# A change to a kernel

A Trainium2 kernel in raw Bass. Each change is traced through the code before it is run; then its result is given, and at the end why.

## The inputs

The reference program's inputs, by name, type and shape:

~~~text
x: float32 [12500, 32]
src: int32 [400000]
dst: int32 [400000]
edge_attr_16: float32 [400000, 16]
edge_attr_32: float32 [400000, 32]
L0_gnn_w1a: float32 [48, 96]
L0_gnn_b1a: float32 [96]
L0_gnn_w1b: float32 [96, 96]
L0_gnn_b1b: float32 [96]
L0_gnn_w2a: float32 [128, 48]
L0_gnn_b2a: float32 [48]
L0_gnn_w2b: float32 [48, 32]
L0_gnn_b2b: float32 [32]
L1_gnn_eps: float32 [1]
~~~

## The kernel

This version passes the check below. Parts that the changes do not touch are left out, as marked.

~~~python
from collections import namedtuple
from contextlib import ExitStack
import concourse.bass as bass
from concourse import mybir
P = 128
WINDOW = 48
WINDOW_SHARE_BITS = 16
WINDOW_SHARE = -(-(1 << WINDOW_SHARE_BITS) // WINDOW)
TILES = 5
CHUNK = TILES * P
SLOTS = 5
ROW_PAD = SLOTS
# ... lines 13 to 24 left out
Pick = namedtuple("Pick", "slot tile row place")
# ... lines 26 to 30 left out
BATCH_SLOTS = ((0, 1), (2, 3), (4,))
# ... lines 32 to 35 left out
def odd(turn):
    return turn.offset % 2
# ... lines 38 to 46 left out
def since(homes, n):
    count = len(homes)
    for back in range(1, count + 1):
        if homes[(n - back) % count] == homes[n]:
            return back
def gnn_kernel(nc, x, src_cols, src_picks, dst_cols, dst_rows, edge16, edge32, w1a, b1a, w1b_t, b1b,
               w2a, b2a, w2b, b2b, eps, out):
    N, D = x.shape
    EDGE_ROWS = edge16.shape[1]
    D_EDGE = EDGE_ROWS // TILES
    PICK_ROW = P - D
    CHUNKS = edge16.shape[0]
    H1 = b1a.shape[0]
    H2 = b2a.shape[0]
    NP = 125
    BLOCKS = N // NP
    ITERS = CHUNKS // SLOTS
    SUMS = H1 + 1
    H2C = H2 + 1
    R_PAD = 64
    PSUM_COLS = 512
    LN_BLOCKS = 20
    LN_STEPS = BLOCKS // LN_BLOCKS
    GROUP = P // D
    GROUPS = BLOCKS // GROUP
    STEP_GROUPS = LN_BLOCKS // GROUP
    ROW_SLOTS = 4
    BATCH = 4
    BATCHES = BLOCKS // BATCH
    PAIRS = BATCH // 2
    AHEAD = 3
    PIECES = BLOCKS // PIECE
    HIGH_BITS = 12
    SUMMANDS = 2 * D + 2
    OUT_PARTS = 5
    LATE_ENDS = (20, 40, 60, 80, 92, 100)
    PLACES = ITERS * PICK_ROWS
    SUM_COLS = max(N + 2 * WINDOW, P * BLOCKS)
    WIDES = 3
    SPLIT_ROWS = (slice(0, 112), slice(112, NP))
    assert ITERS == NP and 2 * D <= SUMS
    assert NP * BLOCKS == N and ITERS * SLOTS == CHUNKS and LN_BLOCKS * LN_STEPS == BLOCKS
# ... lines 89 to 94 stand in the diff
    projected_rows = nc.dram_tensor("projected_rows", [N, H1], F32, kind="Internal").ap()
    hidden_rows = nc.dram_tensor("hidden_rows", [N, D], F32, kind="Internal").ap()
    base_rows = nc.dram_tensor("base_rows", [ITERS, ROW_PAD], I32, kind="Internal").ap()
    base_line = nc.dram_tensor("base_line", [ITERS, SLOTS], F32, kind="Internal").ap()
    owner_rows = nc.dram_tensor("owner_rows", [ITERS, PICK_ROWS, P], F32, kind="Internal").ap()
    assert ROW_PAD == SLOTS
    far_rows = nc.dram_tensor("far_rows", [ITERS, ROW_PAD], I32, kind="Internal").ap()
    with ExitStack() as ctx:
        def sb(name, shape, dt=F32, scope=None):
            return (scope or ctx).enter_context(nc.sbuf_tensor(name, shape, dt))
        def sem(name):
            return ctx.enter_context(nc.semaphore(name))
        nodes = sb("nodes", [P, BLOCKS, D])
        hidden = sb("hidden", [P, BLOCKS, D])
        part_high = sb("part_high", [P, BLOCKS * D], F32R)
        part_low = sb("part_low", [P, BLOCKS * D], F32R)
        stats = sb("stats", [P, 4, BLOCKS])
        sums = sb("sums", [P, SUM_COLS])
        w_edge = sb("w_edge", [P, TILES, H1])
        w1b_ext_t = sb("w1b_ext_t", [P, SUMS])
        w2a_low = sb("w2a_low", [P, H2])
        w_mean = sb("w_mean", [P, P])
        w_out = sb("w_out", [P, GROUP, D])
        bias_self = sb("bias_self", [P, H2])
        eps_col = sb("eps_col", [P, 1])
        one_eps = sb("one_eps", [P, 1])
        ln_eps = sb("ln_eps", [P, 1])
        zero_col = sb("zero_col", [P, 1])
        ident = sb("ident", [P, P])
        window_i = sb("window_i", [P, WINDOW], I32)
        window_f = sb("window_f", [P, WINDOW])
        piece_i = sb("piece_i", [P, PIECES], I32)
        minus_piece = sb("minus_piece", [P, PIECES])
        sources = sb("sources", [P, CHUNKS, TILES], I32)
        destinations = sb("destinations", [P, CHUNKS, TILES], I32)
        offsets = destinations[:, :, :].bitcast(F32)
        places = sb("places", [P, ITERS, PICK_ROWS])
        low = sb("low", [P, SLOTS])
        high = sb("high", [P, SLOTS])
        low_i = sb("low_i", [P, ROW_PAD], I32)
        far_i = sb("far_i", [P, ROW_PAD], I32)
        far_n = sb("far_n", [P, ROW_PAD], I32)
# ... lines 137 to 158 left out
        bank = [ctx.enter_context(nc.psum_tensor(f"bank{k}", [P, PSUM_COLS], F32)) for k in range(8)]
# ... lines 160 to 183 left out
        SCRATCH_ROWS = SCRATCH_EDGES + SLOTS * CHUNK
        SCRATCH = SCRATCH_ROWS + 5 * PLACES
        assert SCRATCH <= SUM_COLS
        sources_by_iter = sources[:, :, :].rearrange("p (i k) t -> p i k t", k=SLOTS)
        by_iter = sums[:, SCRATCH_EDGES:SCRATCH_ROWS].bitcast(I32).rearrange("p (s e) -> p s e", e=CHUNK)
        def carve(n):
            first = SCRATCH_ROWS + n * PLACES
            return sums[:, first:first + PLACES]
# ... lines 192 to 194 left out
        FIRST_CODES = 4
        def move_rows(engine, to, of, done):
            for rows in SPLIT_ROWS:
                engine.dma_start(to(rows), of(rows)).then_inc(done, 16)
        ROWS_MOVED = 16 * len(SPLIT_ROWS)
        def rows_of_batch(picks, b):
            rows = [pick.row for pick in picks if pick.slot in BATCH_SLOTS[b]]
            return slice(min(rows), max(rows) + 1)
# ... lines 203 to 213 left out
        def centre(dve, step, s, blocks_of=ln_blocks):
            b = blocks_of(step)
            mean, total = stats[0:NP, 0, b], stats[0:NP, 1, b]
            nc.vector.tensor_reduce(total, nodes[0:NP, b, :], AX.X, ALU.add).then_inc(s["totals"], 1)
            dve.wait_ge(s["totals"], step + 1)
            nc.vector.tensor_scalar(mean, total, 1.0 / D, None, ALU.mult).then_inc(s["averaged"], 1)
# ... lines 220 to 222 left out
        def add_squares(dve, squares, step, s, blocks_of=ln_blocks):
            dve.wait_ge(s["squared"], step + 1)
            b = blocks_of(step)
            nc.vector.tensor_reduce(stats[0:NP, 1, b], squares[0:NP, 0:b.stop - b.start, :], AX.X,
                                    ALU.add).then_inc(s["spreads"], 1)
# ... lines 228 to 251 left out
        def segments(blocks):
            for j in range(PIECES):
                piece = piece_blocks(j)
                first, last = max(piece.start, blocks.start), min(piece.stop, blocks.stop)
                if first < last:
                    yield j, slice(first - piece.start, last - piece.start), slice(first - blocks.start, last - blocks.start)
# ... lines 258 to 269 left out
        def subtract_high(engine, blocks, high, p):
            for j, of_piece, of_step in segments(blocks):
                whole_blocks = slice(blocks.start + of_step.start, blocks.start + of_step.stop)
                last = engine.tensor_tensor(piece_of(part_low, j)[:, :, of_piece].rearrange("p f b -> p b f"),
# ... lines 274 to 283 left out
        def gathered_rows(k, row):
            flat = gathered[k][:, :, :].rearrange("p t n -> p (t n)")[:, 0:TILES * row]
            return flat.rearrange("p (t n) -> p t n", n=row)
# ... lines 287 to 290 left out
        def borrowed_steps(flat, s):
            return flat[:, s * LN_BLOCKS * D:(s + 1) * LN_BLOCKS * D].rearrange("p (b f) -> p b f", f=D)
        def prepare(scope):
# ... lines 294 to 337 left out
            def copy_projected(copy, on, g, done):
# ... lines 339 to 341 left out
                copy(projected[0:NP, g % ROW_SLOTS, :, :],
                     bank[2 + g % 2][0:NP, 0:GROUP * H1].rearrange("p (j n) -> p j n", n=H1)).then_inc(done, 1)
            with nc.Block() as block:
                @block.sync
                def _(sp):
                    def load_nodes(step):
                        move_rows(sp, lambda rows: nodes[rows, ln_blocks(step), :],
                                  lambda rows: x_view[rows, ln_blocks(step), :], x_in[step])
# ... lines 350 to 361 left out
                    for g in range(GROUPS):
                        done, count = moved(g)
                        sp.wait_ge(done, count)
                        move_rows(sp, lambda rows: projected_view[rows, g * GROUP:(g + 1) * GROUP, :],
                                  lambda rows: projected[rows, g % ROW_SLOTS, :, :], rows_out[g % ROW_SLOTS])
                        if g % STEP_GROUPS == 2:
                            k = g // STEP_GROUPS
                            move_rows(sp, lambda rows: by_iter[rows, k, :], lambda rows: dst_rows[rows, k, :], rows_in)
                        if g == TURN_CODES_AFTER + 1:
                            sp.wait_ge(codes_copied, 2)
                            move_rows(sp, lambda rows: owner_rows[rows, :, :], lambda rows: owner_in[rows, :, :],
# ... lines 373 to 376 left out
                def _(act):
                    def copy_turned(g):
# ... lines 379 to 381 left out
                        nc.scalar.copy(hidden_t[:, g % 2, 0:NP], bank[g % 2][:, 0:NP]).then_inc(turned_copied, 1)
                    def copy_self(g):
                        act.wait_ge(self_products, g + 1)
                        nc.scalar.copy(self_part[0:NP, g * GROUP:(g + 1) * GROUP, :],
                                       bank[4 + g % 2][0:NP, 0:GROUP * H2].rearrange("p (j n) -> p j n", n=H2)
# ... lines 387 to 399 left out
                    for step in range(LN_STEPS):
                        ahead = step + LEAD
                        for n, g in enumerate(groups_of(step)):
# ... lines 403 to 413 left out
                            if g == TURN_CODES_AFTER:
                                act.wait_ge(codes_turned, 2)
                                nc.scalar.copy(owner_in[0:ITERS, 0:FIRST_CODES, :].rearrange("p r e -> p (r e)"),
                                               bank[6][0:ITERS, 0:FIRST_CODES * P]).then_inc(codes_copied, 1)
                                nc.scalar.copy(owner_in[0:ITERS, FIRST_CODES:PICK_ROWS, :].rearrange("p r e -> p (r e)"),
                                               bank[7][0:ITERS, 0:(PICK_ROWS - FIRST_CODES) * P]
# ... lines 420 to 427 left out
                def _(pool):
# ... lines 429 to 437 left out
                    nc.gpsimd.iota(window_i[:, :], pattern=[[1, WINDOW]], base=0,
# ... lines 439 to 455 left out
                def _(pe):
                    pe.wait_ge(ident_ready, 1)
                    def turn(g):
# ... lines 459 to 461 left out
                        nc.tensor.transpose(bank[g % 2][:, 0:NP],
# ... lines 463 to 465 left out
                    for g in range(GROUPS):
# ... lines 467 to 474 left out
                        nc.tensor.matmul(bank[2 + g % 2][0:NP, 0:GROUP * H1], hidden_t[:, g % 2, 0:NP],
# ... lines 476 to 479 left out
                        nc.tensor.matmul(bank[4 + g % 2][0:NP, 0:GROUP * H2], hidden_t[:, g % 2, 0:NP],
                                         w_self[:, :, :].rearrange("p j n -> p (j n)"), start=True,
                                         stop=True).then_inc(self_products, 1)
                        if g == TURN_CODES_AFTER - 1:
                            pe.wait_ge(codes_ready, 1)
                            for pick in sorted(PICK_TABLE, key=lambda pick: pick.row):
                                first = pick.row < FIRST_CODES
                                to = bank[6] if first else bank[7]
                                column = (pick.row if first else pick.row - FIRST_CODES) * P
                                turn_codes = nc.tensor.transpose(to[0:ITERS, column:column + P],
                                                                 codes[:, :, pick.place], ident[:, :])
                                if pick.row in (FIRST_CODES - 1, PICK_ROWS - 1):
                                    turn_codes.then_inc(codes_turned, 1)
                @block.vector
                def _(dve):
# ... lines 495 to 501 left out
                    def divide():
                        dve.wait_ge(division, 2)
                        nc.vector.tensor_scalar(whole, picked_source, 1.0 / BLOCKS, 0.5 / BLOCKS - 0.5, ALU.mult,
                                                ALU.add).then_inc(division, 1)
                        dve.wait_ge(division, 3)
                        nc.vector.scalar_tensor_tensor(out=rest, in0=whole, scalar=float(-BLOCKS), in1=picked_source,
                                                       op0=ALU.mult, op1=ALU.add).then_inc(division, 1)
                    def correct():
# ... lines 510 to 512 left out
                        nc.vector.scalar_tensor_tensor(out=block_of, in0=carry, scalar=float(-BLOCKS), in1=rest,
                                                       op0=ALU.mult, op1=ALU.add).then_inc(division, 1)
                    def encode():
                        dve.wait_ge(division, 6)
                        nc.vector.tensor_tensor(rest, whole, carry, ALU.add).then_inc(division, 1)
# ... lines 518 to 526 left out
                        nc.vector.scalar_tensor_tensor(out=whole.bitcast(F32), in0=rest, scalar=float(PIECES),
                                                       in1=picked_source, op0=ALU.mult, op1=ALU.add
                                                       ).then_inc(codes_ready, 1)
                    def place():
                        nc.vector.scalar_tensor_tensor(out=places[:, :, :].rearrange("p i r -> p (i r)"),
                                                       in0=picked_source, scalar=float(-PIECE), in1=block_of,
                                                       op0=ALU.mult, op1=ALU.add).then_inc(places_ready, 1)
# ... lines 534 to 573 left out
        def sum_near_windows(layer, scope):
            width, row, table = (SUMS, H1, projected_rows) if layer == 0 else (2 * D, D, hidden_rows)
# ... lines 576 to 578 left out
            added = sem(f"added{layer}")
            indexed = sem(f"indexed{layer}")
            laid_out = sem(f"laid_out{layer}")
            rectified = sem(f"rectified{layer}")
# ... lines 583 to 587 left out
            ROUND = sum(PICKS)
# ... lines 589 to 607 left out
            if layer:
                turned = sem("turned2")
                joined = sem("joined")
                stored = sem("stored")
                rows_masked = sem("rows_masked")
                rows_split = sem("rows_split")
                joined_high = sem("joined_high")
                hidden_read = sem("hidden_read")
                message_parts = sb("message_parts", [P, SLOTS, TILES, SUMMANDS], F32R, scope=scope)
                onehot_r = sb("onehot_r", [P, SLOTS, TILES, WINDOW], F32R, scope=scope)
            owner_hot = sb(f"owner_hot{layer}", [P, PIECES * PICKS[1] * P], F32R, scope=scope)
            hot_cols, placed_cols = SLOTS * TILES * WINDOW, 2 * PITCH * D
            if layer == 0:
                hidden_flat = hidden[:, :, :].rearrange("p b f -> p (b f)")
                flat = hidden_flat[:, 0:hot_cols + placed_cols]
                base_all = hidden_flat[:, hot_cols + placed_cols:hot_cols + placed_cols + CHUNKS]
                onehots = flat[:, 0:hot_cols].rearrange("p (k t w) -> p k t w", k=SLOTS, w=WINDOW)
                onehot = [onehots[:, k, :, :] for k in range(SLOTS)]
                placed_flat = flat[:, hot_cols:hot_cols + placed_cols]
            else:
                onehot = [onehot_r[:, k, :, :] for k in range(SLOTS)]
                placed_flat = hidden[:, :, :].rearrange("p b f -> p (b f)")[:, 0:placed_cols]
            owner_homes = [owner_in] if layer == 0 else [owner_in, hidden[:, :, :].rearrange("p b f -> p (b f)")[
                :, placed_cols:placed_cols + PICK_ROWS * P].rearrange("p (r e) -> p r e", e=P)]
            def owners_of(turn):
                return owner_homes[odd(turn) if layer else 0]
            def wait_for_owners(act, turn):
                if layer == 0:
                    act.wait_ge(owners_in[0][0], 16 * number(turn) + 16)
                else:
                    act.wait_ge(owners_in[1][odd(turn)], 16 * (turn.half + turn.offset // 2) + 16)
            placed_halves = placed_flat.rearrange("p (s f b) -> p s f b", s=2, f=D)
            placed_rows = [placed_halves[:, half, :, :] for half in range(2)]
            def batch_hot(b, parity):
                first = PIECES * P * sum(pick.slot < BATCH_SLOTS[b][0] for pick in picks[1])
                rows = rows_of_batch(picks[parity], b)
                return owner_hot[0:NP, first:first + PIECES * P * (rows.stop - rows.start)]
            def pick_hot(pick, j, parity):
                b = BATCH_OF_SLOT[pick.slot]
                hots = batch_hot(b, parity).rearrange("p (j s e) -> p j s e", j=PIECES, e=P)
                return hots[:, j, pick.row - rows_of_batch(picks[parity], b).start, :]
            if layer == 0:
                LOOK, SELECT = 3, 3
                edge_home = [k % 3 for k in range(SLOTS)]
                pick_home = [5 + n % 2 for n in range(ROUND)]
# ... lines 653 to 665 stand in the diff
            piece_order = [PIECES - 1, *range(PIECES - 1)]
            products_of_a_pick = [(j, part) for j in piece_order for part in (part_high, part_low)]
            def picks_of(k, turn):
                return [n for n, pick in enumerate(picks[odd(turn)]) if pick.slot == k]
            def tiles_in(k, parity):
                return TILES - sum(pick.slot == k for pick in picks[parity])
            def picks_before(turn):
                return before(turn, *PICKS)
            def chunks_before(turn):
                return before(turn, SLOTS, SLOTS)
            def place_in_round(n, turn):
                return n + (PICKS[0] if odd(turn) else 0)
            def out_blocks(part):
                return slice(part * BLOCKS // OUT_PARTS, (part + 1) * BLOCKS // OUT_PARTS)
            def picks_ahead(k, turn):
                if layer == 0:
                    return sum(pick.slot < k - 1 for pick in picks[odd(turn)]) - (k == 0)
                return sum(pick.slot < k for pick in picks[odd(turn)])
            def at(turn, k):
                return step_on(turn, k // SLOTS), k % SLOTS
            def count_ahead(engine, half):
                for rate in sorted({2 * SLOTS, sum(PICKS)}):
                    for count in range(4 * rate):
                        engine.lower_val(half * rate + count)
            FIRST, BEFORE_LAST, LAST = Turn(0, 0), Turn(0, ITERS - 2), Turn(0, ITERS - 1)
            HALVES = (ITERS - 1) // 2
            with nc.Block(no_gpsimd_drain=True) as block:
                @block.sync
                def _(sp):
                    def exchange_bounds():
                        sp.wait_ge(bounds_ready, 2)
                        sp.dma_start(base_line, low[0:ITERS, :]).then_inc(bounds_out, 16)
                        sp.dma_start(base_rows, low_i[0:ITERS, :]).then_inc(bounds_out, 16)
                        sp.dma_start(far_rows, far_n[0:ITERS, :]).then_inc(bounds_out, 16)
                        sp.wait_ge(bounds_out, 48)
                        sp.dma_start(base_all[:, :], base_line.rearrange("i s -> (i s)").partition_broadcast(P)
                                     ).then_inc(bounds_in, 16)
                        sp.dma_start(bases[:, :], base_rows.rearrange("i s -> (i s)").unsqueeze(0)
                                     ).then_inc(bounds_in, 16)
                        sp.dma_start(fars[:, :], far_rows.rearrange("i s -> (i s)").unsqueeze(0)
                                     ).then_inc(bounds_in, 16)
                    if layer == 0:
                        sp.dma_start(edges[0:EDGE_ROWS, slots_of(0), 0:P],
                                     edge16[0:SLOTS, :, :].rearrange("k d e -> d k e")).then_inc(edge_in, 16)
                    else:
                        sp.dma_start(edges[:, slots_of(0), :],
                                     edge32[0:SLOTS, :, :, :].rearrange("k p t d -> p k (t d)")).then_inc(edge_in, 16)
                    if layer == 0:
                        sp.wait_ge(owners_out, ROWS_MOVED)
                        load_owners(0, owner_in, owners_in[0][0])
                    else:
                        sp.wait_ge(hidden_read, 1)
                        load_owners(1, owners_of(Turn(0, 1)), owners_in[1][1])
                    if layer == 0:
                        sp.dma_start(destinations[:, :, :], dst_cols).then_inc(destinations_in, 16)
                        exchange_bounds()
                        sp.dma_start(eps_col[:, :], eps.partition_broadcast(P)).then_inc(late_weights_in, 16)
                        sp.dma_start(bias_self[:, :], b2a.partition_broadcast(P)).then_inc(late_weights_in, 16)
                        for j in range(2):
                            sp.dma_start(w_out[j * R_PAD:j * R_PAD + H2, j, :], w2b).then_inc(late_weights_in, 16)
                            sp.dma_start(w_out[j * R_PAD + H2:j * R_PAD + H2C, j, :],
                                         b2b.unsqueeze(0)).then_inc(late_weights_in, 16)
                    if layer == 0:
                        with sp.Fori(0, ITERS - 1) as i:
                            sp.wait_ge(squares_up, NBATCHES * i + NBATCHES)
                            load_owners(i + 1, owner_in, owners_in[0][0])
                    else:
                        def load_second_next(turn):
                            i = number(turn)
                            sp.wait_ge(squares_up, NBATCHES * i + NBATCHES)
                            load_owners(i + 2, owners_of(turn), owners_in[1][odd(turn)])
                        with sp.Fori(0, HALVES - 1) as half:
                            load_second_next(Turn(half, 0))
                            load_second_next(Turn(half, 1))
                        load_second_next(Turn(0, ITERS - 3))
                    if layer:
                        for part in range(OUT_PARTS):
                            sp.wait_ge(joined, (part + 1) * BATCHES // OUT_PARTS)
                            move_rows(sp, lambda rows: out_view[rows, out_blocks(part), :],
                                      lambda rows: nodes[rows, out_blocks(part), :], stored)
                        sp.wait_ge(stored, ROWS_MOVED * OUT_PARTS)
# ... lines 747 to 753 stand in the diff
                            pool.wait_ge(pieces_summed, picks_before(turn) + (ROUND + picks_ahead(k, turn)))
                        pool.sem_inc(opened, 1)
                        for t in range(tiles_in(k, odd(turn))):
                            if t == tiles_in(k, odd(turn)) // 2 and not first:
                                pool.wait_ge(halves_summed, picks_before(turn) + (picks_ahead(k, turn) + 1))
                                pool.sem_inc(opened, 1)
                            pool.indirect_dma_start(
                                gathered_rows(k, row)[:, t, :], None, table,
                                bass.IndirectOffsetOnAxis(ap=index(k, odd(turn))[:, t:t + 1], axis=0)
                            ).then_inc(gather_in[k], 16)
                    for k in range(SLOTS):
                        gathers(k, FIRST, first=True)
                    with pool.Fori(0, HALVES) as half:
                        count_ahead(pool, half)
                        for offset in (1, 2):
                            for k in range(SLOTS):
                                gathers(k, Turn(half, offset))
                @block.tensor
                def _(pe):
                    def sum_pieces(n, turn, early=False):
                        pick, home = picks[odd(turn)][n], place_in_round(n, turn)
                        if n == picks_of(BATCH_SLOTS[BATCH_OF_SLOT[pick.slot]][0], turn)[0]:
                            pe.wait_ge(owners_hot[BATCH_OF_SLOT[pick.slot]], number(turn) + 1)
                        if early or layer and since(pick_home, home) < 6:
                            pe.wait_ge(pieces_placed, picks_before(turn) + (n + ROUND + 1 - since(pick_home, home)))
                        for m, (j, part) in enumerate(products_of_a_pick):
                            rows = piece_of(part, j)
                            last = nc.tensor.matmul(
                                bank[pick_home[home]][:, 0:PITCH * D].rearrange(
                                    "p (f b) -> p f b", b=PITCH)[:, :, 0:rows.shape[2]],
                                pick_hot(pick, j, odd(turn)), rows,
                                start=(m == 0), stop=(m == len(products_of_a_pick) - 1))
                            if m == len(products_of_a_pick) // 2 - 1:
                                last.then_inc(halves_summed, 1)
                        last.then_inc(pieces_summed, 1)
                    def turn_pick(n, turn, early=False):
                        pe.wait_ge(picked, picks_before(turn) + (n + ROUND + 1))
                        if early:
                            pe.wait_ge(picks_copied, picks_before(turn) + (n + ROUND))
                        nc.tensor.transpose(bank[7][:, 0:P], wide_rows[wide_home[place_in_round(n, turn)]][:, :],
                                            ident[:, :]).then_inc(picks_turned, 1)
                    def edge_products(k, turn):
# ... lines 796 to 798 left out
                        nc.tensor.matmul(bank[edge_home[k]][:, 0:TILES * H1], edge_t(k, odd(turn)),
                                         w_edge[:, :, :].rearrange("p t n -> p (t n)"),
                                         start=True, stop=True).then_inc(multiplied, 1)
                    def scatter(k, turn):
                        pe.wait_ge(rectified, chunks_before(turn) + (k + SLOTS + 1))
                        pe.wait_ge(hot, chunks_before(turn) + (k + 1))
                        pe.wait_ge(summed, chunks_before(turn) + (k + SLOTS + 1 - len(window_banks)))
                        for t in range(TILES):
                            last = nc.tensor.matmul(bank[window_home(k, turn)][0:summands, 0:WINDOW],
# ... lines 808 to 810 left out
                    def chunks(turn, first=False, last=False):
                        for k in range(SLOTS):
# ... lines 813 to 823 left out
                            if not (first and k == 0):
# ... lines 825 to 829 left out
                    if layer == 0:
# ... lines 831 to 833 left out
                        nc.tensor.matmul(bank[window_banks[1]][0:SUMS, 0:H2], w1b_ext_t[0:H1, :], w2a_low[0:H1, :],
# ... lines 835 to 844 left out
                    chunks(FIRST, first=True)
# ... lines 846 to 852 left out
                    if layer:
                        pe.wait_ge(summed, SLOTS * ITERS + SLOTS)
                        for q in range(BATCHES):
                            if q >= len(bank):
                                pe.wait_ge(joined, q - len(bank) + 1)
                            for j in range(BATCH):
                                last = nc.tensor.transpose(bank[q % len(bank)][0:NP, j * P:(j + 1) * P],
# ... lines 860 to 862 left out
                def _(act):
                    def make_hots(b, turn):
# ... lines 865 to 870 left out
                        whole_batch = batch_hot(b, odd(turn))
                        hots = whole_batch.rearrange("p (j e) -> p j e", j=PIECES)
                        rows = owners_of(turn)[0:NP, rows_of_batch(picks[odd(turn)], b), :].rearrange("p r e -> p (r e)")
                        for j in range(PIECES):
                            last = nc.scalar.activation(hots[:, j, :], rows, ACT.Square,
# ... lines 876 to 880 left out
                    def copy_pick(n, turn):
                        slot = picks[odd(turn)][n].slot
                        act.wait_ge(picks_turned, picks_before(turn) + (n + ROUND + 1))
                        nc.scalar.copy(edge_t(slot, odd(turn))[PICK_ROW:P, :], bank[7][PICK_ROW:P, 0:P]
                                       ).then_inc(picks_copied, 1)
                    def rectify(k, turn):
                        if layer:
                            act.wait_ge(rows_split, chunks_before(turn) + (k + 1))
                            nc.scalar.activation(message_parts[:, k, :, 0:2 * D], message[k][:, :, 0:2 * D],
                                                 ACT.Relu).then_inc(rectified, 1)
                        else:
                            act.wait_ge(added, chunks_before(turn) + (k + SLOTS + 1))
                            tiles = tiles_in(k, odd(turn))
                            nc.scalar.activation(message[k][:, TILES - 1, 0:row],
                                                 bank[edge_home[k]][:, (TILES - 1) * H1:TILES * H1], ACT.Relu)
                            nc.scalar.activation(message[k][:, 0:tiles, 0:row], gathered_rows(k, row)[:, 0:tiles, :],
                                                 ACT.Relu).then_inc(rectified, 1)
                    def load_edges(turn):
                        i, slots = number(turn), slots_of(odd(turn))
# ... lines 900 to 920 left out
                    act.sem_inc(rectified, SLOTS)
# ... lines 922 to 943 left out
                def _(dve):
# ... lines 945 to 972 left out
                    def finish_preparation():
                        nc.vector.tensor_reduce(far_max[:, :], fars[:, :], AX.X, ALU.max).then_inc(farthest, 1)
                        dve.wait_ge(late_weights_in, 16 * N_LATE_WEIGHTS)
                        nc.vector.tensor_scalar(one_eps[:, :], eps_col[:, :], 1.0, None, ALU.add)
                        nc.vector.tensor_tensor(self_part[0:NP, :, :], self_part[0:NP, :, :],
                                                spread(bias_self[0:NP, :], BLOCKS, 1), ALU.add)
                        dve.wait_ge(farthest, 1)
                        nc.vector.tensor_copy(far_flag[:, :], far_max[:, :])
                    def select(n, turn, early=False):
                        pick, place = picks[odd(turn)][n], place_in_round(n, turn)
                        placed = placed_rows[placed_home[place]]
                        done = picks_before(turn)
                        dve.wait_ge(pieces_summed, done + (n + ROUND + 1))
                        if early:
                            dve.wait_ge(picked, done + (n + ROUND + 1 - since(placed_home, place)))
                        if n == 0:
                            dve.wait_ge(laid_out, 2 * number(turn) + 2)
                        nc.vector.scalar_tensor_tensor(
                            out=placed[:, :, :], in0=spread(window_f[:, 0:PITCH], D, 1),
                            scalar=places_now[:, odd(turn), pick.place:pick.place + 1],
                            in1=bank[pick_home[place]][:, 0:PITCH * D].rearrange("p (f b) -> p f b", f=D),
                            op0=ALU.is_equal, op1=ALU.mult).then_inc(pieces_placed, 1)
                        dve.wait_ge(pieces_placed, done + (n + ROUND + 1))
                        if layer == 0:
                            rows = wide_rows[wide_home[place]][:, PICK_ROW:P]
                        else:
                            rows = gathered_rows(pick.slot, row)[:, pick.tile, :]
                        nc.vector.tensor_reduce(rows, placed[:, :, :], AX.X, ALU.add).then_inc(picked, 1)
                    def mark(k, turn):
                        nc.vector.tensor_tensor(
                            onehot[k][:, :, :], spread(ramp[window_home(k, turn)], TILES, 1),
                            spread(offsets_now[:, odd(turn), k, :], WINDOW, 2), ALU.is_equal).then_inc(hot, 1)
                    def add_edges(k, turn):
                        counts = [16 * tiles_in(k, parity) for parity in range(2)]
                        dve.wait_ge(gather_in[k], before(turn, *counts) + counts[odd(turn)])
                        if layer == 0:
                            dve.wait_ge(multiplied, chunks_before(turn) + (k + SLOTS + 1))
                            tiles = tiles_in(k, odd(turn))
                            other = bank[edge_home[k]][:, 0:tiles * H1].rearrange("p (t n) -> p t n", n=H1)
                        else:
                            if k == 0:
                                dve.wait_ge(edge_in, 16 * number(turn) + 16)
                            dve.wait_ge(picked, picks_before(turn) + (picks_of(k, turn)[-1] + ROUND + 1))
# ... lines 1016 to 1024 stand in the diff
                                                ALU.arith_shift_right, ALU.logical_shift_left
                                                ).then_inc(rows_masked, 1)
                        dve.wait_ge(rows_masked, chunks_before(turn) + (k + 1))
                        nc.vector.tensor_tensor(low_rest, rows, high, ALU.subtract).then_inc(rows_split, 1)
                    def window_bases(chunk, count):
                        _, loaded = nc.values_load_multi_w_load_instructions(
                            bases[0:1, bass.ds(chunk, count)], engines=[mybir.EngineType.DVE], min_val=0, max_val=N - 1,
                            skip_runtime_bounds_check_because="find_bounds keeps every base within 0 and N - 1")
                        return loaded
                    def add_window(k, turn, base):
                        dve.wait_ge(windows, chunks_before(turn) + (k + SLOTS + 1))
                        dve.wait_ge(summed, chunks_before(turn) + (k + SLOTS))
                        nc.vector.tensor_tensor(sums[0:width, bass.ds(base, WINDOW)],
                                                sums[0:width, bass.ds(base, WINDOW)],
                                                bank[window_home(k, turn)][0:width, 0:WINDOW],
                                                ALU.add).then_inc(summed, 1)
                    def lay_out(turn):
                        i, parity = number(turn), odd(turn)
                        nc.vector.tensor_copy(offsets_now[:, parity, :, :], offsets[:, bass.ds(SLOTS * i, SLOTS), :]
                                              ).then_inc(laid_out, 1)
                        nc.vector.tensor_copy(places_now[:, parity, :],
                                              places[:, bass.ds(i, 1), :].rearrange("p o r -> p (o r)")
                                              ).then_inc(laid_out, 1)
                    def next_indices(turn):
                        nc.vector.tensor_copy(indices[:, odd(turn), :, :],
                                              sources[:, bass.ds(SLOTS * number(turn), SLOTS), :]).then_inc(indexed, 1)
                    def chunks(turn, first=False, last=False):
                        skipped = 2 if first else 0
                        bases_now = window_bases(SLOTS * number(turn) - 2 + skipped, SLOTS - skipped)
                        if not last:
                            next_indices(step_on(turn, 1))
                            lay_out(step_on(turn, 1))
                        for k in range(SLOTS):
                            earlier, slot = at(turn, k - 2)
                            closes = k >= skipped
                            base = bases_now[k - skipped] if closes else None
                            add_edges(k, turn)
                            if layer:
                                split_rows(k, turn)
                            if closes:
                                add_window(slot, earlier, base)
# ... lines 1066 to 1072 left out
                    dve.sem_inc(added, SLOTS)
# ... lines 1074 to 1079 left out
                    else:
                        nc.vector.scalar_tensor_tensor(out=nodes[0:NP, :, :], in0=hidden[0:NP, :, :],
                                                       scalar=one_eps[0:NP, 0:1], in1=nodes[0:NP, :, :],
                                                       op0=ALU.mult, op1=ALU.add).then_inc(hidden_read, 1)
                        nc.vector.memset(message_parts[:, :, :, 2 * D:SUMMANDS].bitcast(F32), 0.0)
                    if layer == 0:
                        dve.wait_ge(w_mean_made, 1)
                        nc.vector.tensor_copy(w_mean[0:SUMS, 0:H2], bank[window_banks[1]][0:SUMS, 0:H2]
# ... lines 1088 to 1095 left out
                    chunks(FIRST, first=True)
# ... lines 1097 to 1107 left out
                    def join(q, half, done):
                        b = slice(q * BATCH, (q + 1) * BATCH)
                        turned_rows = bank[q % len(bank)][0:NP, 0:BATCH * P].rearrange("p (b n) -> p b n", n=P)
                        nc.vector.tensor_tensor(nodes[0:NP, b, :], nodes[0:NP, b, :],
                                                turned_rows[:, :, half * D:(half + 1) * D], ALU.add).then_inc(done, 1)
# ... lines 1113 to 1120 left out
        def sum_far_windows(layer):
            width, row, table = (SUMS, H1, projected_rows) if layer == 0 else (D, D, hidden_rows)
# ... lines 1123 to 1126 left out
            far_onehot = messages[:, TILES:2 * TILES, 0:WINDOW]
            added, moved, hot, window = far_added, far_moved, far_hot, far_window
# ... lines 1129 to 1132 left out
            def chunk_messages(i, k):
                chunk = SLOTS * i + k
                with nc.Block() as block:
# ... lines 1136 to 1146 left out
                    def _(pool):
                        pool.wait_ge(staged, 16)
                        for t in range(TILES):
                            pool.indirect_dma_start(
                                gathered_rows(0, row)[:, t, :], None, table,
# ... lines 1152 to 1154 left out
                    def _(pe):
                        if layer == 0:
                            pe.wait_ge(edge_in, 16)
                            nc.tensor.matmul(bank[0][:, 0:TILES * H1], edge_t(0, 0)[0:EDGE_ROWS + 1, :],
# ... lines 1159 to 1161 left out
                    def _(act):
                        act.wait_ge(added, 1)
                        nc.scalar.activation(message[0][:, :, 0:row], gathered_rows(0, row), ACT.Relu)
                    @block.vector
                    def _(dve):
# ... lines 1167 to 1169 left out
                        if layer == 0:
                            dve.wait_ge(multiplied, 1)
                            other = bank[0][:, 0:TILES * H1].rearrange("p (t n) -> p t n", n=H1)
                        else:
                            dve.wait_ge(edge_in, 16)
                            other = edge_r(0, 0)
                        nc.vector.tensor_tensor(gathered_rows(0, row), gathered_rows(0, row), other,
                                                ALU.add).then_inc(added, 1)
                clear(staged, edge_in, multiplied, added)
            def add_window(base, w):
                with nc.Block() as block:
                    @block.vector
                    def _(dve):
                        nc.vector.tensor_scalar(far_offset[:, :], far_offset[:, :], float(-WINDOW), None,
                                                ALU.add).then_inc(moved, 1)
                        dve.wait_ge(moved, 1)
                        nc.vector.tensor_tensor(far_onehot, spread(window_f[:, :], TILES, 1),
                                                spread(far_offset[:, :], WINDOW, 2), ALU.is_equal).then_inc(hot, 1)
                        dve.wait_ge(window, 1)
                        first = nc.s_assert_within(base + w * WINDOW, 0, N - 1 + WINDOW)
                        nc.vector.tensor_tensor(sums[0:width, bass.ds(first, WINDOW)],
                                                sums[0:width, bass.ds(first, WINDOW)],
                                                bank[3][0:width, 0:WINDOW], ALU.add)
                    @block.tensor
                    def _(pe):
                        pe.wait_ge(hot, 1)
                        for t in range(TILES):
                            last = nc.tensor.matmul(bank[3][0:width, 0:WINDOW], message[0][:, t, 0:width],
# ... lines 1198 to 1201 left out
            with nc.If(some > 0):
                with nc.Fori(0, ITERS) as i:
                    for k in range(SLOTS):
                        chunk_messages(i, k)
                        base = nc.values_load(bases[0:1, bass.ds(ROW_PAD * i + k, 1)], min_val=0, max_val=N - 1)
                        last = nc.values_load(fars[0:1, bass.ds(ROW_PAD * i + k, 1)], min_val=0,
                                              max_val=(N - 1) // WINDOW)
# ... lines 1209 to 1217 left out
        def update_nodes(scope):
            inverse = sb("inverse", [P, 2, BATCH], scope=scope)
            update = sb("update", [P, AHEAD, BATCH, R_PAD], scope=scope)
# ... lines 1221 to 1251 left out
            with nc.Block(no_gpsimd_drain=True) as block:
                @block.tensor
                def _(pe):
                    def mean(q):
                        if q >= AHEAD:
                            pe.wait_ge(scaled, q - AHEAD + 1)
                        for j in range(BATCH):
                            last = nc.tensor.matmul(bank[q % AHEAD][0:NP, j * P:(j + 1) * P],
# ... lines 1260 to 1262 left out
                    def turn(q):
# ... lines 1264 to 1268 left out
                        for j in range(PAIRS):
                            last = nc.tensor.transpose(
                                bank[TURN + q % 2][:, j * NP:(j + 1) * NP],
# ... lines 1272 to 1277 left out
                    for q in range(BATCHES):
# ... lines 1279 to 1283 left out
                        for j in range(PAIRS):
                            last = nc.tensor.matmul(bank[OUTPUT + q % 2][0:NP, j * P:(j + 1) * P],
# ... lines 1286 to 1292 left out
                def _(act):
# ... lines 1294 to 1307 left out
                    for q in range(BATCHES):
# ... lines 1309 to 1313 left out
                        nc.scalar.copy(update_t[:, q % 2, :, 0:NP],
                                       bank[TURN + q % 2][:, 0:PAIRS * NP].rearrange("p (j n) -> p j n", n=NP)
# ... lines 1316 to 1328 left out
                def _(dve):
                    def first_layer(q):
                        s = q % AHEAD
                        dve.wait_ge(means, q + 1)
                        view = bank[s][0:NP, 0:BATCH * P].rearrange("p (b n) -> p b n", n=P)
# ... lines 1334 to 1343 left out
                        nc.vector.tensor_tensor(update[0:NP, s, :, 0:H2], update[0:NP, s, :, 0:H2],
                                                self_part[0:NP, blocks(q), :], ALU.add).then_inc(shifted, 1)
# ... lines 1346 to 1357 left out
                    for q in range(BATCHES):
# ... lines 1359 to 1362 left out
                        nc.vector.tensor_tensor(by_pair, by_pair,
                                                bank[OUTPUT + q % 2][0:NP, 0:PAIRS * P].rearrange(
                                                    "p (j c) -> p j c", c=P)[:, :, 0:2 * D], ALU.add).then_inc(advanced, 1)
# ... lines 1366 to 1382 left out
                def _(sp):
                    load_owners(0, owner_in, owners_in[1][0])
                    for step in range(LATE_STEPS):
                        sp.wait_ge(normed, step + 1)
                        move_rows(sp, lambda rows: hidden_view[rows, late_blocks(step), :],
                                  lambda rows: hidden[rows, late_blocks(step), :], hidden_out)
# ... lines 1389 to 1436 left out
~~~

## The check

Each version is built for the chip and then run in the instruction-level simulator with its race detector on. The run must end, and the outputs must be finite and agree with the reference within bounds. A version can fail by a data race, a semaphore race, a deadlock, NaN or inf, wrong values, a read of memory that it has not written, or a refusal by the build. The simulator fills memory that was never written with NaN and refuses most reads of bytes that still belong to an earlier tile.

## Change 1, to the kernel above

~~~diff
--- before.py
+++ after.py
@@ -89,6 +89,7 @@
     assert GROUP * GROUPS == BLOCKS and BATCH * BATCHES == BLOCKS and LN_BLOCKS % BATCH == 0
     assert (WINDOW - 1) * WINDOW_SHARE < 1 << WINDOW_SHARE_BITS and ITERS < P and H2C <= R_PAD and BATCH * H2C <= PSUM_COLS
     assert PIECES >= 3 and STEP_GROUPS == SLOTS and LN_STEPS >= 3 and PITCH <= WINDOW
+    assert TILES * D <= PSUM_COLS // 2
     assert PITCH * D <= PSUM_COLS and EDGE_ROWS < PICK_ROW and PIECE <= PITCH == BLOCKS - (PIECES - 1) * PIECE
     assert all(block * PIECE_SHARE >> PIECE_SHARE_BITS == block // PIECE for block in range(BLOCKS))
     assert all(end % BATCH == 0 for end in LATE_ENDS) and LATE_ENDS[-1] == BLOCKS and PAIRS * NP <= PSUM_COLS and BATCHES % OUT_PARTS == 0 and BATCH * P <= PSUM_COLS
@@ -653,13 +654,18 @@
                 wide_home = [0, 1, 2, 0, 1] * 2
             else:
                 LOOK, SELECT = 2, 1
-                pick_home = [0, 1, 2, 5, 6, 7, 0, 1, 2, 5, 6, 7, 2, 5]
+                pick_home = [0, 1, 2, 5, 6, 0, 1, 2, 5, 6, 0, 1, 2, 5]
+                ROW_BANK = 7
             window_banks = (3, 4)
             summands = width if layer == 0 else SUMMANDS
             def summand(k, t):
                 return message[k][:, t, 0:width] if layer == 0 else message_parts[:, k, t, :]
             def window_home(k, turn):
                 return window_banks[(odd(turn) + k) % 2]
+            def row_sums(k, turn):
+                first = (odd(turn) + k) % 2 * (PSUM_COLS // 2)
+                flat = bank[ROW_BANK][:, first:first + TILES * D]
+                return flat.rearrange("p (t d) -> p t d", d=D)
             placed_home = [n % 2 for n in range(ROUND)]
             ramp = {home: bank[home][:, PSUM_COLS - WINDOW:PSUM_COLS] for home in window_banks}
             GEN_STEP = (0, 1, 3) if layer == 0 else (0, 2, 4)
@@ -747,7 +753,10 @@
                 @block.gpsimd
                 def _(pool):
                     def gathers(k, turn, first=False):
-                        pool.wait_ge(rectified, chunks_before(turn) + (k + 1))
+                        if layer == 0:
+                            pool.wait_ge(rectified, chunks_before(turn) + (k + 1))
+                        elif not first:
+                            pool.wait_ge(added, chunks_before(turn) + (k + 1))
                         if not first:
                             if k == 0:
                                 pool.wait_ge(indexed, number(turn))
@@ -1016,9 +1025,10 @@
                             tiles = TILES
                             other = edge_r(k, odd(turn))
                         rows = gathered_rows(k, row)[:, 0:tiles, :]
-                        nc.vector.tensor_tensor(rows, rows, other, ALU.add).then_inc(added, 1)
+                        total = rows if layer == 0 else row_sums(k, turn)
+                        nc.vector.tensor_tensor(total, rows, other, ALU.add).then_inc(added, 1)
                     def split_rows(k, turn):
-                        rows = gathered_rows(k, row)
+                        rows = row_sums(k, turn)
                         high, low_rest = message[k][:, :, 0:D], message[k][:, :, D:2 * D]
                         dve.wait_ge(added, chunks_before(turn) + (k + SLOTS + 1))
                         nc.vector.tensor_scalar(high.bitcast(I32), rows.bitcast(I32), HIGH_BITS, HIGH_BITS,
~~~

### Trace

1. The diff, hunk by hunk.
 - Hunk 1 adds `assert TILES * D <= PSUM_COLS // 2`.
 - Hunk 2 (layer 1 only) changes `pick_home` from six banks to five, sets `ROW_BANK = 7`, and adds `row_sums(k, turn)`: 160 columns in half `(odd(turn) + k) % 2` of bank 7.
 - Hunk 3 changes Pool's gather wait in layer 1 from `rectified` to `added`, with no such wait when `first`.
 - Hunk 4 sends layer 1's edge sum to `row_sums` instead of back into `gathered_rows`; `split_rows` reads it there.

2. Sizes. `STEP_GROUPS == SLOTS` gives 20 / GROUP = 5, so GROUP = 4 and D = 32. `LATE_ENDS[-1] == BLOCKS` gives 100 blocks, N = 12500, ITERS = 125. TILES * D = 160, so the assert holds. The halves are columns 0:160 and 256:416, inside one 2 KiB bank. The output `[128, 5, 32]` matches `gathered_rows(k, row)`, where row = D, and `edge_r`, since tiles = TILES.

3. Operand legality. The add has two SBUF inputs and an fp32 output in PSUM. The Trainium skill's PSUM page allows VectorE 4-byte writes there and at most one PSUM tensor input. The mask reads only `rows.bitcast(I32)` from PSUM, 4-byte aligned. The subtract reads `rows` from PSUM and `high` from SBUF. Each is within the rule. The columns read are exactly those the add wrote, so no unwritten PSUM is read, and VectorE reads do not depend on the accumulate bits.

4. Who else uses bank 7 in layer 1? `pick_home` no longer holds 7 and `window_banks` is (3, 4). `edge_home` exists only in layer 0. `turn_pick` uses bank 7 together with `wide_home`, which layer 1 does not define, and `copy_pick` only reads there what `turn_pick` wrote. The final transposes use `bank[q % len(bank)]`, so q = 7 writes bank 7, but after `pe.wait_ge(summed, SLOTS * ITERS + SLOTS)`. The last `summed` needs the last `windows`, hence `scatter`, hence `rectified`, hence `rows_split`, the last read of bank 7. No bank collision follows.

5. The new `pick_home` is 0,1,2,5,6,0,1,2,5,6,0,1,2,5: 14 entries, like the old list and like 7 layer-0 wide pairs cut to ROUND. Distances: n = 0..3 give 4 (place 0 looks back to place 10), place 4 looks back to place 9, distance 9, and places 5..13 give 5. Every place except 4 therefore takes `pe.wait_ge(pieces_placed, ... + (n + ROUND + 1 - since(...)))`. `select` n brings that count to n + ROUND + 1, so the wait is for exactly the previous reader of the bank.

6. Place 4 has no explicit wait unless early. The old list left distances of 6 and 8 without one. Is 9 covered? Place 3 of the same round, issued earlier on PE, waits for the pick four before it, which is five before place 4. VectorE is FIFO, and each `select` waits on its own `pieces_placed`, so the pick nine before is placed as well. Covered by PE's own previous wait.

7. Can the new waits deadlock? LOOK = 2: PE sums chunk k+2 near step k. With distances of 4 or 5 and two picks a chunk, the last pick of k+2 waits for a pick of chunk k, which VectorE selects at step k-1 (SELECT = 1). That step needs `add_edges(k-1)`, whose picks were already summed, and `add_window` of chunk k-3, scattered earlier on PE. Gathers of k-1 wait on `pieces_summed` for earlier slots and on the first half of that slot's own sum, both past. Even a wait reaching chunk k+1 would need only `add_edges(k)` and the window of k-2, also past. The exact order in PE's `chunks` is left out; neither placing of scatter(k-1) against the sum closes this cycle. For the early picks the counts start from ROUND: n = 0 needs ROUND - 3.

8. The gather's new wait. `dve.sem_inc(added, SLOTS)` starts the count at 5, and `split_rows` shows add (k, turn) reaching chunks_before + k + 6. Pool's gather for turn 1, slot 0 waits for 5 + 1 = 6, which is add (0, turn 0). Slot 4 of turn 1 waits for 10, add (4, turn 0). Turn 62, slot 2 waits for 313, which is 5 + 308, chunk 307 = (61, 2). The last turn, 124, slot 4 waits for 625, add (123, 4). Each is the reader of the buffer being overwritten; nothing after that add reads `gathered_rows`, since `split_rows` now reads PSUM. The earlier `select` write into the buffer was waited for by `picked` before the add.

9. `first=True` has no wait. Formerly it was met by `act.sem_inc(rectified, SLOTS)`, which no data instruction carries. The buffers' older users are in earlier blocks. The lines before that increment and the end of the previous block, including its `hidden_out` wait, are left out; nothing printed shows the increment ordering data.

10. What did the `rectified` wait order besides the gather? `split_rows(k, turn)` overwrites `message[k]`, which ACT's `rectify(k, turn-1)` reads, and the old route to VectorE ran through gather and `gather_in`. Does another route remain? At linear chunk j, VectorE has run `add_window` through j-3, each with a wait on `windows`. PE's scatter of j-3 follows in order the scatter of j-5, which waited on `rectified` of j-5. So chunk 5's mask is after rectify of chunk 0, via the window of chunk 2. Likewise `message_parts[k]` is rewritten only after scatter j-5 has finished reading.

11. The half of bank 7 is reused every two chunks: slot 4 of turn 0 has parity 0, slot 0 of turn 1 has parity 1, so linear chunks alternate. Is add j+2 ordered after subtract j? Windows reach only j-1 by then, too early. But VectorE waits on `added` and `rows_masked` of j+1 first, and both instructions follow subtract j on the same engine, which the skill calls strict FIFO. A completed later instruction covers the earlier read, and a write behind that wait cannot overtake it. The read-after-write inside a chunk is closed by `dve.wait_ge(added, ...)`, and `high` by `rows_masked`.

12. Pool running ahead: `gather_in[k]` can rise for the next turn only after the add whose VectorE wait already passed, so counts cannot mix. `next_indices` rewrites the parity last gathered one turn back, after all those `gather_in` waits. `select` for the next turn writes `gathered_rows(k)` tiles outside the gathered range, after the previous add on VectorE, which `split_rows` waits for. Pool's constants for `count_ahead` have the same form as before.

13. Weighing. The riskiest access is the gather released by `added`, since it dropped the link to `rectified`; the `windows` wait in `add_window` restores the order for `message[k]`, and `rows_masked` of the next chunk closes the two-half reuse of bank 7. No fault was found in printed lines; the remaining doubt is the left-out opening of ACT and PE's chunk order. The forecast is a pass.

Verdict before the run: it passes the check (chance of passing: 84 in 100).

### Result

The version passed the check. It also gave the right result on a Trainium2 chip.

## Why change 1 passed

A near version failed with a data race:

~~~text
PsumBankConflict: PSUM bank conflict (core 0): PE WRITE(bank3) and the earlier DVE WRITE(bank3) both use PSUM bank 3, partitions 0-31, and nothing orders them: the earlier instruction is DVE instruction #3774 and engine PE is only synchronized with DVE instructions through #3763.
Prior Instruction I-8502 : DVE TensorTensor wait:S[picked1]>=18 out=[dt.float32@bank3_set+96:[[512, 128], [1, 160]]] in=[dt.float32@gathered2_set:[[480, 128], [1, 160]], dt.float32@edges_set+320:[[1600, 128], [1, 160]]] op=AluOpType.add  update:S[added1]++1
[cut]
~~~

From that version to this one:

~~~diff
--- before.py
+++ after.py
@@ -90,5 +90,5 @@
     assert (WINDOW - 1) * WINDOW_SHARE < 1 << WINDOW_SHARE_BITS and ITERS < P and H2C <= R_PAD and BATCH * H2C <= PSUM_COLS
     assert PIECES >= 3 and STEP_GROUPS == SLOTS and LN_STEPS >= 3 and PITCH <= WINDOW
-    assert 3 * WINDOW + TILES * D <= PSUM_COLS
+    assert TILES * D <= PSUM_COLS // 2
     assert PITCH * D <= PSUM_COLS and EDGE_ROWS < PICK_ROW and PIECE <= PITCH == BLOCKS - (PIECES - 1) * PIECE
     assert all(block * PIECE_SHARE >> PIECE_SHARE_BITS == block // PIECE for block in range(BLOCKS))
@@ -655,5 +655,6 @@
             else:
                 LOOK, SELECT = 2, 1
-                pick_home = [0, 1, 2, 5, 6, 7, 0, 1, 2, 5, 6, 7, 2, 5]
+                pick_home = [0, 1, 2, 5, 6, 0, 1, 2, 5, 6, 0, 1, 2, 5]
+                ROW_BANK = 7
             window_banks = (3, 4)
             summands = width if layer == 0 else SUMMANDS
@@ -663,5 +664,6 @@
                 return window_banks[(odd(turn) + k) % 2]
             def row_sums(k, turn):
-                flat = bank[window_home(k, turn)][:, 2 * WINDOW:2 * WINDOW + TILES * D]
+                first = (odd(turn) + k) % 2 * (PSUM_COLS // 2)
+                flat = bank[ROW_BANK][:, first:first + TILES * D]
                 return flat.rearrange("p (t d) -> p t d", d=D)
             placed_home = [n % 2 for n in range(ROUND)]
~~~

The place most likely to break was the bank that holds the edge sums. A PSUM bank and 32-partition quadrant shared by TensorE and VectorE must be ordered as bank × quadrant, not by columns; the skill's PSUM page states that rule and the near version's message applies it.

There `row_sums` lay in `bank[window_home(k, turn)]`, columns from `2 * WINDOW` = 96. The message names the pair: the VectorE add that increments `added1`, writing `bank3_set+96`, and a PE write to bank 3 (the PE instruction itself is cut). That PE write is likely `scatter`, which fills `bank[window_home(k, turn)][0:summands, 0:WINDOW]`. Its columns 0:48 are disjoint from 96:256, yet it conflicts. Its `summed` wait orders it only after an older window's addition, not after a later chunk's add into the same bank.

In this version `ROW_BANK = 7` takes the sums, and the new `pick_home` holds only 0, 1, 2, 5 and 6, so in the layer's main loop PE writes nothing to bank 7 in the printed lines. The transposes at `q % len(bank)` = 7 come after `pe.wait_ge(summed, SLOTS * ITERS + SLOTS)`. The price is shorter bank reuse, which `since(pick_home, home) < 6` covers with a `pieces_placed` wait.

The trace in hindsight. The forecast was right. Step 4 decided it: no other main-loop user of bank 7. Steps 5 and 7 contain false words. Step 5: the distances recount correctly, but its "like 7 layer-0 wide pairs cut to ROUND" is wrong, since layer 0's `wide_home` is five entries times two, 10. Step 7: "With distances of 4 or 5" omits place 4's 9, which step 6 treats, and its "two picks a chunk" is too many: the 14 places of `pick_home` serve the ten chunks of two turns, so some chunks have fewer than two picks. The counts 6, 10, 313 and 625 in step 8 recount correctly. Steps 7 and 9 rest partly on left-out lines: PE's order in `chunks` and the end of the previous block. The pass settles both doubts for the simulator, and the chip gave the right result.

To carry over. When a VectorE result moves into PSUM, list every TensorE write and every ScalarE read or write to that bank in the quadrants the result touches, disjoint columns included, and find what orders each; after shrinking a bank rotation, recompute the reuse distances against the waits.
